# A change to a kernel

A Trainium2 kernel in raw Bass. Each change is traced through the code before it is run; then its result is given, and at the end why.

## The inputs

The reference program's inputs, by name, type and shape:

~~~text
L0_attn_x: float32 [2, 1024, 256]
L0_attn_Wqk: float32 [256, 256]
L0_attn_bqk: float32 [256]
L0_attn_Wv: float32 [256, 256]
L0_attn_bv: float32 [256]
L0_attn_Wu: float32 [256, 256]
L0_attn_bu: float32 [256]
L0_attn_Wo: float32 [256, 256]
L0_attn_bo: float32 [256]
L0_attn_ln_g: float32 [256]
L0_attn_ln_b: float32 [256]
L0_ffn_gate_w: float32 [8, 256]
L0_ffn_w1: float32 [8, 512, 256]
L0_ffn_w2: float32 [8, 256, 512]
L0_ffn_w3: float32 [8, 512, 256]
~~~

## The kernel

This version passes the check below. Parts that the changes do not touch are left out, as marked.

~~~python
import math
from contextlib import ExitStack
import concourse.bass as bass
from concourse import mybir
F32 = mybir.dt.float32
F16 = mybir.dt.float16
I32 = mybir.dt.int32
ALU = mybir.AluOpType
ACT = mybir.ActivationFunctionType
AX = mybir.AxisListType
P = 128
D = 256
KD = D // P
TOKENS = 2048
BATCHES = 2
TT = TOKENS // P
TB = TT // BATCHES
NP = TT // 2
HD = 16
E = 8
I = 512
IC = I // P
TOPK = 2
ST = TOPK * TOKENS // P + E - 1
PADS = ST - TOPK * TOKENS // P
WCOLS = 2 * KD * I + IC * D
W1, W3, W2 = 0, KD * I, 2 * KD * I
ROW = D + 2
AC = E + 4 * D
GATE, WU, WQ, WO = 0, E, E + D, E + 3 * D
SCALE = 64.0
K_SCALE = SCALE
V_SCALE = 2.0 * SCALE
KV_SCALE = 1.0 / K_SCALE
EPS = 1e-5
BIG = 1e30
CH = 4
XM = CH + (TT - CH) // 2
DVE_TURNED = (5, 9, 13)
DVE_LO = 13
POOL_COLS = W2 * 3 // 4
NEWTON = 3
ROUTE_WORDS = 3 * TT * E + 2 * TOPK * TT * E + 6 * TT + TOPK * TT + E * TT + 5 * E + E * E \
    + ST * (E - 1) + ST + PADS * E + PADS
RSQRT_OPS = 2 + 3 * NEWTON
def build(nc, x, wattn, wexp, params, bias_rows, out):
    ctx = ExitStack()
    with ctx:
        def sb(name, shape, dt=F32):
            return ctx.enter_context(nc.sbuf_tensor(name, shape, dt))
        def psum(name):
            return ctx.enter_context(nc.psum_tensor(name, [P, 512], F32))
        def sem(name):
            return ctx.enter_context(nc.semaphore(name))
        def view(base, start, shape, dt=F32):
            n = 1
            for s in shape:
                n *= s
            words = n if dt != F16 else n // 2
            v = base[:, start:start + words]
            if dt != F32:
                v = v.bitcast(dt)
            if len(shape) == 2:
                v = v.rearrange("p (a b) -> p a b", b=shape[1])
            if len(shape) == 3:
                v = v.rearrange("p (a b c) -> p a b c", b=shape[1], c=shape[2])
            return v
        regions = sb("regions", [P, (E + 2) * WCOLS])
        w16 = regions[:, 0:E * WCOLS].bitcast(F16).rearrange("p (e h c) -> p e h c", e=E, h=2)
        attn32 = view(regions, 9 * WCOLS, [KD * AC])
        wa16 = sb("wa16", [P, 2, KD * AC], F16)
        area = sb("area", [P, TT * D])
        xrow = sb("xrow", [P, TT, ROW])
        xT = sb("xT", [P, TT, 2 * KD, P], F16)
        uT = xT[:, :, :, :].rearrange("p t c i -> p (t c i)").bitcast(F32)
        kT = sb("kT", [P, TT, 2 * KD, P], F16)
        xn32 = kT[:, :, :, :].rearrange("p t c i -> p (t c i)").bitcast(F32).rearrange("p (t d) -> p t d", d=D)
        padrow = sb("padrow", [P, ROW])
        qv_bias = sb("qv_bias", [2, 2 * D])
        qv_bias32 = sb("qv_bias32", [2, 2 * D])
        qv_bias16 = sb("qv_bias16", [2, 2 * D], F16)
        row_no = sb("row_no", [2, 1])
        o_bias = sb("o_bias", [P, D])
        par = sb("par", [P, 3, KD])
        ident = sb("ident", [P, P], F16)
        strict = sb("strict", [P, P], F16)
        ones = sb("ones", [P, P], F16)
        kv_mask = sb("kv_mask", [P, P])
        rev = sb("rev", [P, E])
        before = sb("before", [P, E, E])
# ... lines 91 to 101 left out
        padslot = sb("padslot", [P, PADS], I32)
# ... lines 103 to 106 left out
        newton = sb("newton", [P, 2, TT])
        shift = sb("shift", [P, TT])
        kv32 = [view(area, 512 * r, [2 * D]) for r in range(CH)]
        krow = view(area, 2048, [CH, 2 * D], F16)
        n32 = view(area, 512, [2, D])
        n16 = view(area, 1024, [2, 2 * D], F16)
        yT = view(area, 1536, [KD, 2 * P])
        z32 = view(area, 2048, [KD * 2 * P])
        z16 = view(area, 2560, [2, KD * 2 * P], F16)
        fin = view(area, 3072, [2, D])
        stats2 = view(area, 3584, [2, 6])
        mv2 = view(area, 3600, [2, 2])
        rstd2 = view(area, 3608, [2])
        stage = regions[:, E * WCOLS:(E + 2) * WCOLS]
        xg = [view(stage, 256 * r, [2 * KD, P], F16) for r in range(4)]
        meta = [view(stage, 1024 + 4 * r, [2]) for r in range(4)]
        s32 = [view(stage, 1040 + 512 * r, [I]) for r in range(2)]
        h32 = [view(stage, 2064 + 512 * r, [I]) for r in range(2)]
        h16 = [view(stage, 3088 + 512 * r, [2, I], F16) for r in range(2)]
        ysb = [view(stage, 4112 + 256 * r, [D]) for r in range(2)]
        hT = [view(stage, 4624 + 512 * r, [2 * IC, P], F16) for r in range(2)]
        bank = [psum(f"bank{i}") for i in range(8)]
        ps_gate, ps_route, ps_total = bank[0], bank[1], bank[4]
        ps_qv, ps_kv = bank[2:4] + bank[6:8], bank[4:6]
        ps_x, ps_u = ps_qv, bank[0:2]
        ps_a, ps_b = bank[0:2], bank[2:4]
        ps_y = bank[4:6]
        ps_c0, ps_c1 = bank[6], bank[7]
        slots = nc.dram_tensor("slots", [ST * P, ROW], F32, kind="Internal").ap()
        x_first = sem("x_first")
        x_mid = sem("x_mid")
        x_last = sem("x_last")
        attn_loaded = sem("attn_loaded")
        bias_loaded = sem("bias_loaded")
        raw_loaded = [sem(f"raw_loaded{e}") for e in range(E)]
        pool_const = sem("pool_const")
        consts_ready = sem("consts_ready")
        log_scale_set = sem("log_scale_set")
        qv_bias_loaded = sem("qv_bias_loaded")
# ... lines 146 to 171 left out
        mask_ready = sem("mask_ready")
        totals_done = sem("totals_done")
        ranks_done = sem("ranks_done")
        gate_ready = sem("gate_ready")
        slot_ready = sem("slot_ready")
        scattered1 = [sem(f"scattered1_{g}") for g in range(TT // CH)]
        pads_scattered = sem("pads_scattered")
        gate2_placed = sem("gate2_placed")
        scattered2 = sem("scattered2")
        base_written = sem("base_written")
        qv_done = sem("qv_done")
        exps_ready = sem("exps_ready")
        kv32_ready = sem("kv32_ready")
        kh_ready = sem("kh_ready")
        kl_ready = sem("kl_ready")
        kT_done = sem("kT_done")
        kv_mm = sem("kv_mm")
        kvm_ready = sem("kvm_ready")
        kv_hi = sem("kv_hi")
# ... lines 191 to 193 left out
        hT_done = [sem(f"hT_done{r}") for r in range(2)]
        a_done = sem("a_done")
        b_done = sem("b_done")
        s_ready = sem("s_ready")
        h_ready = sem("h_ready")
        hh_ready = sem("hh_ready")
        hl_ready = sem("hl_ready")
        y_done = sem("y_done")
        y_ready = sem("y_ready")
        y_added = sem("y_added")
        u_done = sem("u_done")
        uT_ready = sem("uT_ready")
        gates_ready = sem("gates_ready")
        o_done = sem("o_done")
        c_stats = sem("c_stats")
        c_mv = sem("c_mv")
        c_rstd = sem("c_rstd")
        n_ready = sem("n_ready")
        nh_ready = sem("nh_ready")
        nl_ready = sem("nl_ready")
        nT_done = sem("nT_done")
        yT_ready = sem("yT_ready")
        z_ready = sem("z_ready")
        zh_ready = sem("zh_ready")
        zl_ready = sem("zl_ready")
        f_done = sem("f_done")
        fin_ready = sem("fin_ready")
        fin_added = sem("fin_added")
        held = sem("held")
        def wait(eng, semaphore, value):
            if not (isinstance(value, int) and value <= 0):
                eng.wait_ge(semaphore, value)
        def is_first(s):
            return isinstance(s, int) and s == 0
        def hold(eng, semaphore, value):
            eng.wait_ge(semaphore, value)
            eng.sem_inc(held, 1)
        x_tiles = x.rearrange("(t p) d -> p t d", p=P)
        out_pairs = out[0:TOKENS, :].rearrange("(i j p) d -> p i j d", j=2, p=P)
        slot_tiles = slots.rearrange("(s p) c -> p s c", p=P)
        slots16 = slots.bitcast(F16).rearrange("(s p) c -> s p c", p=P)
        xrow16 = xrow[:, :, 0:D].bitcast(F16)
        STEPS = [(2, NP // BATCHES + 1, 0), (NP // BATCHES + 1, NP + 1, 1)]
        TAIL = range(4 * (NP + 1), ST)
        block = ctx.enter_context(nc.Block())
        @block.sync
        def _(sp):
            sp.dma_start(view(area, 0, [CH, D]), x_tiles[:, 0:CH, :]).then_inc(x_first, 16)
            sp.dma_start(qv_bias[:], bias_rows[0:2 * D].partition_broadcast(2)).then_inc(qv_bias_loaded, 16)
            sp.dma_start(view(area, CH * D, [XM - CH, D]), x_tiles[:, CH:XM, :]).then_inc(x_mid, 16)
            sp.dma_start(view(area, XM * D, [TT - XM, D]), x_tiles[:, XM:TT, :]).then_inc(x_last, 16)
            sp.dma_start(attn32, wattn).then_inc(attn_loaded, 16)
            sp.dma_start(par[:], params).then_inc(bias_loaded, 16)
            sp.dma_start(o_bias[:], bias_rows[2 * D:3 * D].partition_broadcast(P)).then_inc(bias_loaded, 16)
            def load_expert(e):
                sp.dma_start(regions[:, (e + 2) * WCOLS:(e + 3) * WCOLS], wexp[e]).then_inc(raw_loaded[e], 16)
            for e in range(E - 1):
                load_expert(e)
            sp.wait_ge(attn_lo, 1 + KD)
            load_expert(E - 1)
            def transpose_k(g):
                sp.wait_ge(kl_ready, CH * (g + 1))
                sp.dma_start_transpose(kT[:, CH * g:CH * (g + 1), :, :].rearrange("p t c i -> p (t c) i"),
                                       krow[:, :, :].rearrange("p t d -> p (t d)")).then_inc(kT_done, 16)
            transpose_k(0)
            transpose_k(1)
            sp.dma_start(out[0:TOKENS, :], x).then_inc(base_written, 16)
            sp.wait_ge(consts_ready, 1)
            sp.dma_start(out[TOKENS:TOKENS + P, :], padrow[:, 0:D]).then_inc(base_written, 16)
            transpose_k(2)
            for g in range(TT // CH):
                sp.wait_ge(scattered1[g], 16 * CH)
            sp.wait_ge(pads_scattered, 16 * PADS)
            sp.wait_ge(scattered2, 16 * TT)
            sp.wait_ge(w_lo, E - 2)
            def load_x(t, r, first=False):
                if not first:
                    hold(sp, b_done, t - 3)
                sp.dma_start_transpose(
                    xg[r], slots16[bass.ds(t, 1), :, 0:2 * D].rearrange("a p c -> (a p) c")
                ).then_inc(xg_loaded[r], 16)
            def slot_step(t, r, first=False, more=True):
                r2 = r % 2
                hold(sp, hl_ready, t + 1)
                if not (first and r < 2):
                    hold(sp, y_done, t - 1)
                sp.dma_start_transpose(hT[r2], h16[r2][:, :, :].rearrange("p h i -> p (h i)")
                                       ).then_inc(hT_done[r2], 16)
                if more:
                    load_x(t + 3, (r + 3) % 4, first and r == 0)
                if not first:
                    hold(sp, y_added, 16 * (t - 3))
                sp.dma_start(meta[r], slot_tiles[:, bass.ds(t, 1), D:ROW].rearrange("p a c -> p (a c)")
                             ).then_inc(meta_loaded[r], 16)
            for r in range(3):
                load_x(r, r, True)
            transpose_k(3)
            for r in range(4):
                slot_step(r, r, first=True)
            with sp.Fori(1, NP + 1) as s:
                for r in range(4):
                    slot_step(4 * s + r, r)
            for t in TAIL:
                slot_step(t, t % 4, more=t + 3 < ST)
            sp.wait_ge(y_added, 16 * ST)
            sp.wait_ge(fin_added, 16 * NP)
        @block.gpsimd
        def _(pool):
            g = nc.gpsimd
            g.memset(ident[:], 0.0).then_inc(pool_const, 1)
            g.memset(strict[:], 1.0).then_inc(pool_const, 1)
            g.memset(kv_mask[:], KV_SCALE / (K_SCALE * V_SCALE)).then_inc(pool_const, 1)
            g.memset(before[:], 1.0).then_inc(pool_const, 1)
            g.memset(padrow[:], 0.0).then_inc(pool_const, 1)
            g.memset(ones[:], 1.0).then_inc(pool_const, 1)
            g.iota(rev[:], pattern=[[-1, E]], base=E, channel_multiplier=0,
                   allow_small_or_imprecise_dtypes=True).then_inc(pool_const, 1)
            g.iota(step128[:], pattern=[[P, TT]], base=0, channel_multiplier=0,
                   allow_small_or_imprecise_dtypes=True).then_inc(pool_const, 1)
            g.iota(tile_no[:], pattern=[[1, ST]], base=0, channel_multiplier=0,
                   allow_small_or_imprecise_dtypes=True).then_inc(pool_const, 1)
            g.iota(pad_no[:], pattern=[[P, PADS]], base=0, channel_multiplier=1,
                   allow_small_or_imprecise_dtypes=True).then_inc(pool_const, 1)
            g.iota(xrow[:, :, D:D + 1].bitcast(I32), pattern=[[P, TT], [0, 1]], base=0,
                   channel_multiplier=1).then_inc(pool_const, 1)
            g.iota(row_no[:], pattern=[[0, 1]], base=0, channel_multiplier=1,
                   allow_small_or_imprecise_dtypes=True).then_inc(pool_const, 1)
            pool.wait_ge(pool_const, 12)
            g.affine_select(out=ident[:], in_=ident[:], compare_op=ALU.not_equal, fill=1.0, base=0,
                            pattern=[[-1, P]], channel_multiplier=1).then_inc(pool_const, 1)
            g.affine_select(out=strict[:], in_=strict[:], compare_op=ALU.is_gt, fill=0.0, base=0,
                            pattern=[[1, P]], channel_multiplier=-1).then_inc(pool_const, 1)
            g.affine_select(out=before[:], in_=before[:], compare_op=ALU.is_gt, fill=0.0, base=0,
                            pattern=[[1, E], [-1, E]], channel_multiplier=0).then_inc(pool_const, 1)
            blocks = kv_mask[:, :].rearrange("p (g d) -> p g d", d=HD)
            g.affine_select(out=blocks, in_=blocks, compare_op=ALU.is_ge, fill=0.0, base=0,
                            pattern=[[-HD, P // HD], [0, HD]], channel_multiplier=1).then_inc(pool_const, 1)
            g.iota(padrow[:, D:D + 1].bitcast(I32), pattern=[[0, 1]], base=TOKENS,
                   channel_multiplier=1).then_inc(pool_const, 1)
            pool.wait_ge(pool_const, 17)
            g.affine_select(out=blocks, in_=blocks, compare_op=ALU.is_ge, fill=0.0, base=HD - 1,
                            pattern=[[HD, P // HD], [0, HD]], channel_multiplier=-1).then_inc(consts_ready, 1)
            pool.wait_ge(qv_bias_loaded, 16)
            g.tensor_scalar(qv_bias[:, 0:D], qv_bias[:, 0:D], SCALE, SCALE, ALU.mult, ALU.add
                            ).then_inc(bias_scaled, 1)
            g.tensor_scalar(qv_bias[:, D:2 * D], qv_bias[:, D:2 * D], SCALE, None, ALU.mult
                            ).then_inc(bias_scaled, 1)
            for t in range(DVE_LO):
                pool.wait_ge(xh_ready, t + 1)
                g.tensor_tensor(xrow16[:, t, D:2 * D], xn32[:, t, :], xrow16[:, t, 0:D],
                                ALU.subtract).then_inc(xl_ready, 1)
            pool.wait_ge(bias_hi, 1)
            g.tensor_scalar(qv_bias32[:], qv_bias16[:], row_no[:, 0:1], None, ALU.mult).then_inc(bias_lo, 1)
            pool.wait_ge(bias_lo, 1)
            g.tensor_tensor(qv_bias16[:], qv_bias[:], qv_bias32[:], ALU.subtract).then_inc(bias_lo, 1)
            pool.wait_ge(w_scaled, 1)
            g.tensor_tensor(w16[:, 0, 1, 0:POOL_COLS], regions[:, 2 * WCOLS:2 * WCOLS + POOL_COLS],
                            w16[:, 0, 0, 0:POOL_COLS], ALU.subtract).then_inc(w_lo_pool, 1)
            def scatter(index, row):
                return g.indirect_dma_start(slots, bass.IndirectOffsetOnAxis(ap=index, axis=0), row, None)
            pool.wait_ge(slot_ready, 1)
            pool.wait_ge(xl_ready, DVE_LO)
            pool.wait_ge(xl_dve, TT - DVE_LO)
            pool.wait_ge(gate_ready, 2)
            for t in range(TT):
                scatter(slot[:, 0, t:t + 1], xrow[:, t, :]).then_inc(scattered1[t // CH], 16)
            pool.wait_ge(slot_ready, 2)
            for c in range(PADS):
                scatter(padslot[:, c:c + 1], padrow[:]).then_inc(pads_scattered, 16)
            for c in range(TT // CH):
                pool.wait_ge(gate2_placed, c + 1)
                for t in range(CH * c, CH * (c + 1)):
                    scatter(slot[:, 1, t:t + 1], xrow[:, t, :]).then_inc(scattered2, 16)
            def add_expert(t, r, r2):
                hold(pool, y_ready, t + 1)
                g.indirect_dma_start(out, bass.IndirectOffsetOnAxis(ap=meta[r][:, 0:1].bitcast(I32), axis=0),
                                     ysb[r2], None, compute_op=ALU.add).then_inc(y_added, 16)
                pool.wait_ge(y_added, 16 * (t + 1))
            def add_attention(p):
                hold(pool, fin_ready, p + 1)
                g.dma_start(out_pairs[:, bass.ds(p, 1), :, :].rearrange("p a j d -> p (a j) d"), fin,
                            accum_op=ALU.add).then_inc(fin_added, 16)
                pool.wait_ge(fin_added, 16 * (p + 1))
            def step(s):
                add_expert(4 * s, 0, 0)
                add_expert(4 * s + 1, 1, 1)
                if not is_first(s):
                    add_attention(s - 1)
                add_expert(4 * s + 2, 2, 0)
                add_expert(4 * s + 3, 3, 1)
            pool.wait_ge(base_written, 32)
            step(0)
            step(1)
            for lo, hi, b in STEPS:
                with pool.Fori(lo, hi) as s:
                    step(s)
            for t in TAIL:
                add_expert(t, t % 4, t % 2)
        @block.scalar
        def _(act):
            a = nc.scalar
            act.wait_ge(log_scale_set, 1)
            a.activation(warm[:], log_scale[:], ACT.Exp).then_inc(warm_done, 1)
            act.wait_ge(bias_scaled, 2)
            a.activation(qv_bias16[:], qv_bias[:], ACT.Copy).then_inc(bias_hi, 1)
            def x_hi(t):
                act.wait_ge(xn_ready, t + 1)
                a.activation(xrow16[:, t, 0:D], xn32[:, t, :], ACT.Copy).then_inc(xh_ready, 1)
            def xT_out(t):
                act.wait_ge(x_turned, t + 1)
                a.activation(xT[:, t, :, :].rearrange("p c i -> p (c i)"), ps_x[t % CH][:],
                             ACT.Copy).then_inc(xT_act, 1)
            act.wait_ge(shift_ready, 1)
            for t in range(CH):
                a.activation(xn32[:, t, :], view(area, t * D, [D]), ACT.Identity, bias=shift[:, t:t + 1],
                             scale=rstd[:, t:t + 1]).then_inc(xn_ready, 1)
                x_hi(t)
            for t in range(CH):
                xT_out(t)
            act.wait_ge(attn_loaded, 16)
            a.activation(wa16[:, 0, :], attn32, ACT.Copy, scale=SCALE).then_inc(attn_hi, 1)
            x_hi(CH)
            x_hi(CH + 1)
# ... lines 417 to 423 left out
            def raw(e):
                return regions[:, (e + 2) * WCOLS:(e + 3) * WCOLS]
            def hi(e):
                act.wait_ge(raw_loaded[e], 16)
                a.activation(w16[:, e, 0, :], raw(e), ACT.Copy, scale=SCALE).then_inc(w_hi, 1)
            hi(0)
            act.wait_ge(w_hi, 1)
            part = raw(0)[:, 0:POOL_COLS]
            a.activation(part, part, ACT.Copy, scale=SCALE).then_inc(w_scaled, 1)
            act.wait_ge(gap_ready, 1)
            a.activation(gate2[:], gap_in[:], ACT.Exp, scale=1.0 / SCALE).then_inc(gexp_ready, 1)
            hi(1)
            def exps(i):
                for r in range(CH):
# ... lines 438 to 442 left out
                    a.activation(kv32[r][:, 0:D], ps_qv[r][:, 0:D], ACT.Exp, bias=log_scale[:, 0:1],
                                 scale=1.0 / SCALE).then_inc(exps_ready, 1)
                    a.activation(kv32[r][:, D:2 * D], ps_qv[r][:, D:2 * D], ACT.Tanh, scale=0.5 / SCALE
                                 ).then_inc(exps_ready, 1)
            def halves(i, tiles=range(CH)):
                if i > 0:
                    act.wait_ge(kT_done, 16 * i)
                for r in tiles:
                    t = CH * i + r
                    act.wait_ge(kv32_ready, 2 * (t + 1))
                    a.activation(krow[:, r, 0:D], kv32[r][:, 0:D], ACT.Copy, bias=-SCALE
                                 ).then_inc(kh_ready, 1)
                    a.activation(kv32[r][:, 0:D], kv32[r][:, 0:D], ACT.Copy, bias=-SCALE
                                 ).then_inc(kh_ready, 1)
            def kv_halves(b):
                act.wait_ge(kvm_ready, 2 * (b + 1))
                a.activation(kv16[:, b, 0, :], kvm[:, :, :].rearrange("p c d -> p (c d)"), ACT.Copy
                             ).then_inc(kv_hi, 1)
            def u_out(p):
                act.wait_ge(u_done, p + 1)
                if p == 0:
                    act.wait_ge(bias_loaded, 32)
                for c in range(KD):
                    a.activation(uT[:, (p * KD + c) * 2 * P:(p * KD + c + 1) * 2 * P],
                                 ps_u[p % 2][:, c * 2 * P:(c + 1) * 2 * P], ACT.Identity,
                                 bias=par[:, 0, c:c + 1], scale=1.0 / SCALE).then_inc(uT_ready, 1)
            exps(0)
            halves(0, range(2))
# ... lines 471 to 500 left out
            kv_halves(1)
            def silu(t, r2):
                act.wait_ge(a_done, t + 1)
                wait(act, h_ready, t - 1)
                a.activation(s32[r2], ps_a[r2][:], ACT.Silu, scale=1.0 / SCALE).then_inc(s_ready, 1)
            def h_hi(t, r2, visit2):
                act.wait_ge(h_ready, t + 1)
                wait(act, hT_done[r2], 16 * visit2)
                a.activation(h16[r2][:, 0, :], h32[r2], ACT.Copy).then_inc(hh_ready, 1)
            def y_out(t, r, r2, visit):
                act.wait_ge(y_done, t + 1)
                act.wait_ge(meta_loaded[r], 16 * (visit + 1))
                wait(act, y_added, 16 * (t - 1))
                a.activation(ysb[r2], ps_y[r2][:, 0:D], ACT.Copy, scale=meta[r][:, 1:2]
                             ).then_inc(y_ready, 1)
            def u_gates(p):
                pair = uT[:, bass.ds(p * KD * 2 * P, KD * 2 * P)]
                if is_first(p):
                    act.wait_ge(uT_ready, KD * NP)
                a.activation(pair, pair, ACT.Silu).then_inc(gates_ready, 1)
            def n_hi(p):
                act.wait_ge(n_ready, 2 * (p + 1))
                if is_first(p):
                    act.wait_ge(kT_done, 16 * (TT // CH))
                wait(act, nT_done, p)
                a.activation(n16[:, :, 0:D], n32, ACT.Copy).then_inc(nh_ready, 1)
            def y_norm(p):
                act.wait_ge(nT_done, p + 1)
                wait(act, z_ready, p)
                for c in range(KD):
                    a.activation(yT[:, c, :], ps_c0[:, c * 2 * P:(c + 1) * 2 * P], ACT.Identity,
                                 bias=par[:, 2, c:c + 1], scale=par[:, 1, c:c + 1]).then_inc(yT_ready, 1)
            def z_hi(p):
                act.wait_ge(z_ready, p + 1)
                wait(act, f_done, p)
                a.activation(z16[:, 0, :], z32, ACT.Copy).then_inc(zh_ready, 1)
            def step(s, b):
                t = 4 * s
                p = None if is_first(s) else s - 1
                silu(t, 0)
                h_hi(t, 0, 2 * s)
                if p is not None:
                    u_gates(p)
                    y_out(t - 2, 2, 0, s - 1)
                silu(t + 1, 1)
                if p is not None:
                    n_hi(p)
                h_hi(t + 1, 1, 2 * s)
                if p is not None:
                    y_out(t - 1, 3, 1, s - 1)
                silu(t + 2, 0)
                h_hi(t + 2, 0, 2 * s + 1)
                y_out(t, 0, 0, s)
                if p is not None:
                    y_norm(p)
                    z_hi(p)
                silu(t + 3, 1)
                h_hi(t + 3, 1, 2 * s + 1)
                y_out(t + 1, 1, 1, s)
# ... lines 560 to 572 left out
        def _(dve):
            v = nc.vector
            v.memset(log_scale[:], math.log(SCALE) - 1.0).then_inc(log_scale_set, 1)
            def rsqrt(y, var, ve, sq, eps, done, call):
                n = [RSQRT_OPS * call]
                def link(instruction):
                    n[0] = n[0] + 1
                    instruction.then_inc(done, 1)
                    dve.wait_ge(done, n[0])
# ... lines 582 to 588 left out
            def norm(t0, n, call):
                for t in range(t0, t0 + n):
                    if t == CH:
                        dve.wait_ge(x_mid, 16)
                    if t == XM:
                        dve.wait_ge(x_last, 16)
                    v.bn_stats(stats[:, t, :], area[:, t * D:(t + 1) * D]).then_inc(st_done, 1)
                for t in range(t0, t0 + n):
                    dve.wait_ge(st_done, t + 1)
# ... lines 598 to 603 left out
            def rows(t0, n):
                for t in range(t0, t0 + n):
                    v.tensor_scalar(xn32[:, t, :], area[:, t * D:(t + 1) * D], rstd[:, t:t + 1], shift[:, t:t + 1],
                                    ALU.mult, ALU.add).then_inc(xn_ready, 1)
            def attn_part(chunks, c0, c1):
                def cols(u):
                    return u.rearrange("p (k c) -> p k c", c=AC)[:, chunks, c0:c1]
                v.scalar_tensor_tensor(cols(wa16[:, 1, :]), cols(attn32), SCALE, cols(wa16[:, 0, :]),
                                       ALU.mult, ALU.subtract).then_inc(attn_lo, 1)
            def x_lo_dve(t):
                dve.wait_ge(xh_ready, t + 1)
                v.tensor_tensor(xrow16[:, t, D:2 * D], xn32[:, t, :], xrow16[:, t, 0:D],
                                ALU.subtract).then_inc(xl_dve, 1)
            def xT_out_dve(t):
                dve.wait_ge(x_turned, t + 1)
                v.tensor_copy(xT[:, t, :, :].rearrange("p c i -> p (c i)"), ps_x[t % CH][:]
                              ).then_inc(xT_dve, 1)
# ... lines 621 to 633 left out
            def expert_lo(e):
                dve.wait_ge(w_hi, e + 1)
                v.scalar_tensor_tensor(w16[:, e, 1, :], regions[:, (e + 2) * WCOLS:(e + 3) * WCOLS], SCALE,
                                       w16[:, e, 0, :], ALU.mult, ALU.subtract).then_inc(w_lo, 1)
            def k_map(t):
                r = t % CH
                dve.wait_ge(exps_ready, 2 * t + 2)
                v.scalar_tensor_tensor(kv32[r][:, 0:D], kv32[r][:, 0:D], SCALE, ps_qv[r][:, 0:D],
                                       ALU.min, ALU.max).then_inc(kv32_ready, 1)
            def v_map(t):
                r = t % CH
                dve.wait_ge(exps_ready, 2 * t + 2)
                v.scalar_tensor_tensor(kv32[r][:, D:2 * D], kv32[r][:, D:2 * D], 1.0,
                                       ps_qv[r][:, D:2 * D], ALU.add, ALU.mult).then_inc(kv32_ready, 1)
            def kv_maps(i):
                for t in range(CH * i, CH * (i + 1)):
                    k_map(t)
                    v_map(t)
            at = [TT * D - ROUTE_WORDS]
            def tmp(shape):
                n = 1
                for s in shape:
                    n *= s
                at[0] += n
                return view(area, at[0] - n, shape)
            count = [0]
            def chain(instruction, meanwhile=None, t=0):
                count[0] += 1
                instruction.then_inc(route_step, 1)
                if meanwhile:
                    meanwhile(t)
                dve.wait_ge(route_step, count[0])
# ... lines 666 to 677 left out
            def per_tile(u):
                return u.unsqueeze(2).broadcast_to([P, TT, E])
            def per_expert(u):
                return u.unsqueeze(1).broadcast_to([P, TT, E])
            dve.wait_ge(consts_ready, 1)
            dve.wait_ge(scores_done, TT)
            sc = ps_gate[:, 0:TT * E].rearrange("p (t e) -> p t e", e=E)
# ... lines 685 to 690 left out
            chain(v.tensor_reduce(second, sc2, AX.X, ALU.max))
            v.tensor_tensor(gap_in[:], second, first, ALU.subtract).then_inc(gap_ready, 1)
            chain(v.tensor_tensor(hit2, sc2, per_tile(second), ALU.is_equal))
            chain(v.tensor_tensor(pick, hit2, per_expert(rev[:]), ALU.mult))
            chain(v.tensor_reduce(i2, pick, AX.X, ALU.max))
            chain(v.tensor_tensor(hit2, per_expert(rev[:]), per_tile(i2), ALU.is_equal))
            v.tensor_tensor(m16[:], hit1, hit2, ALU.add).then_inc(mask_ready, 1)
            def first_expert_rest(_):
                dve.wait_ge(w_hi, 1)
                v.scalar_tensor_tensor(w16[:, 0, 1, POOL_COLS:WCOLS],
                                       regions[:, 2 * WCOLS + POOL_COLS:3 * WCOLS], SCALE,
                                       w16[:, 0, 0, POOL_COLS:WCOLS], ALU.mult, ALU.subtract
                                       ).then_inc(w_lo_0, 1)
            dve.wait_ge(gexp_ready, 1)
            chain(v.tensor_scalar(ge1, gate2[:], SCALE, SCALE, ALU.mult, ALU.add))
            chain(v.reciprocal(gap, ge1))
            v.tensor_copy(xrow[:, :, D + 1:D + 2], gap.unsqueeze(2)).then_inc(gate_ready, 1)
            v.tensor_tensor(gate2[:], gate2[:], gap, ALU.mult).then_inc(gate_ready, 1)
            dve.wait_ge(totals_done, 1)
# ... lines 710 to 731 left out
            chain(v.tensor_reduce(padn, padf, AX.X, ALU.add))
            v.tensor_tensor(padslot[:], padn, pad_no[:], ALU.add).then_inc(slot_ready, 1)
            chain(v.tensor_tensor(end, base, tiles, ALU.add), k_map, 2)
            chain(v.tensor_tensor(expf, end[:, 0:E - 1].unsqueeze(1).broadcast_to([P, ST, E - 1]),
# ... lines 736 to 738 left out
            def k_lo(i):
                for r in range(CH):
                    t = CH * i + r
                    dve.wait_ge(kh_ready, 2 * (t + 1))
                    v.tensor_tensor(krow[:, r, D:2 * D], kv32[r][:, 0:D], krow[:, r, 0:D],
                                    ALU.subtract).then_inc(kl_ready, 1)
            def kv_blocks(b):
                dve.wait_ge(kv_mm, TB * (b + 1))
                if b > 0:
                    dve.wait_ge(kv_ready, b)
                for c in range(KD):
                    v.tensor_tensor(kvm[:, c, :], ps_kv[c][:, 0:P], kv_mask[:], ALU.mult
                                    ).then_inc(kvm_ready, 1)
            def kv_lo(b):
                dve.wait_ge(kv_hi, b + 1)
                v.tensor_tensor(kv16[:, b, 1, :], kvm[:, :, :].rearrange("p c d -> p (c d)"),
                                kv16[:, b, 0, :], ALU.subtract).then_inc(kv_ready, 1)
            def second_gates(c):
                dve.wait_ge(scattered1[c], 16 * CH)
                v.tensor_copy(xrow[:, CH * c:CH * (c + 1), D + 1:D + 2],
                              gate2[:, CH * c:CH * (c + 1)].unsqueeze(2)).then_inc(gate2_placed, 1)
            v_map(3)
            expert_lo(1)
            k_lo(0)
            expert_lo(2)
            kv_maps(1)
            expert_lo(3)
            k_lo(1)
            for c in range(3):
# ... lines 768 to 780 left out
            kv_lo(1)
            def h_mul(t, r2):
                dve.wait_ge(b_done, t + 1)
                dve.wait_ge(s_ready, t + 1)
                wait(dve, hh_ready, t - 1)
                v.scalar_tensor_tensor(h32[r2], ps_b[r2][:], 1.0 / SCALE, s32[r2],
                                       ALU.mult, ALU.mult).then_inc(h_ready, 1)
            def h_lo(t, r2):
                dve.wait_ge(hh_ready, t + 1)
                v.tensor_tensor(h16[r2][:, 1, :], h32[r2], h16[r2][:, 0, :], ALU.subtract
                                ).then_inc(hl_ready, 1)
            def center(p):
# ... lines 793 to 795 left out
                for j in range(2):
                    v.bn_stats(stats2[:, j, :], ps_c1[:, j * D:(j + 1) * D]).then_inc(c_stats, 1)
                for j in range(2):
                    hold(dve, c_stats, 2 * p + j + 1)
# ... lines 800 to 806 left out
            def n_lo(p):
                dve.wait_ge(nh_ready, p + 1)
                v.tensor_tensor(n16[:, :, D:2 * D], n32, n16[:, :, 0:D], ALU.subtract
                                ).then_inc(nl_ready, 1)
            def z_mul(p):
                dve.wait_ge(yT_ready, 2 * (p + 1))
                dve.wait_ge(gates_ready, p + 1)
                v.tensor_tensor(z32, yT[:, :, :].rearrange("p c t -> p (c t)"),
                                uT[:, bass.ds(p * KD * 2 * P, KD * 2 * P)], ALU.mult).then_inc(z_ready, 1)
            def z_lo(p):
                dve.wait_ge(zh_ready, p + 1)
                v.tensor_tensor(z16[:, 1, :], z32, z16[:, 0, :], ALU.subtract).then_inc(zl_ready, 1)
            def finish(p):
                dve.wait_ge(f_done, p + 1)
                wait(dve, fin_added, 16 * p)
                v.scalar_tensor_tensor(fin, ps_c1[:, :].rearrange("p (j d) -> p j d", d=D), 1.0 / SCALE,
                                       o_bias[:].unsqueeze(1).broadcast_to([P, 2, D]),
                                       ALU.mult, ALU.add).then_inc(fin_ready, 1)
            def step(s, b):
                t = 4 * s
                p = None if is_first(s) else s - 1
                h_mul(t, 0)
                h_lo(t, 0)
                if p is not None:
                    center(p)
                h_mul(t + 1, 1)
                h_lo(t + 1, 1)
                if p is not None:
                    n_lo(p)
                h_mul(t + 2, 0)
                h_lo(t + 2, 0)
                if p is not None:
                    z_mul(p)
                    z_lo(p)
                h_mul(t + 3, 1)
                h_lo(t + 3, 1)
                if p is not None:
                    finish(p)
            dve.wait_ge(w_lo, E - 1)
            step(0, 0)
            step(1, 0)
            for lo, hi, b in STEPS:
                with dve.Fori(lo, hi) as s:
                    step(s, b)
            for t in TAIL:
                h_mul(t, t % 2)
                h_lo(t, t % 2)
        @block.tensor
        def _(pe):
            mm = nc.tensor.matmul
            PASSES = ((0, 0), (0, 1), (1, 0))
            def turn_x(t):
                if t < DVE_LO:
                    pe.wait_ge(xl_ready, t + 1)
                else:
                    pe.wait_ge(xl_dve, t + 1 - DVE_LO)
                if t >= CH:
# ... lines 864 to 868 left out
            def wait_xT(t):
                if t in DVE_TURNED:
                    pe.wait_ge(xT_dve, DVE_TURNED.index(t) + 1)
                else:
                    pe.wait_ge(xT_act, t + 1 - sum(u < t for u in DVE_TURNED))
            def score(t):
                wait_xT(t)
                for k in range(KD):
                    for n, (w, d) in enumerate(PASSES):
                        last = mm(ps_gate[:, t * E:(t + 1) * E], xT[:, t, KD * d + k, :],
                                  wa16[:, w, k * AC + GATE:k * AC + GATE + E],
                                  start=(k == 0 and n == 0), stop=(k == KD - 1 and n == 2))
                last.then_inc(scores_done, 1)
            pe.wait_ge(consts_ready, 1)
            for t in range(TT):
                turn_x(t)
# ... lines 885 to 890 left out
            def qv(t):
                r = t % CH
                wait(pe, kv32_ready, 2 * (t + 1 - CH))
                mm(ps_qv[r][:], ones[0:2, :], qv_bias16[:], start=True, stop=False)
                for k in range(KD):
                    for n, (w, d) in enumerate(PASSES):
                        last = mm(ps_qv[r][:], xT[:, t, KD * d + k, :],
                                  wa16[:, w, k * AC + WQ:k * AC + WQ + 2 * D],
                                  start=False, stop=(k == KD - 1 and n == 2))
                last.then_inc(qv_done, 1)
# ... lines 901 to 954 left out
            def expert_of(t):
                return pe.value_load(tile_expert[0:1, bass.ds(t, 1)], min_val=0, max_val=E - 1)
# ... lines 957 to 989 left out
            def turn(p):
                pe.wait_ge(nl_ready, p + 1)
                wait(pe, yT_ready, 2 * p)
                for c in range(KD):
                    for j in range(2):
                        for w in range(2):
                            last = mm(ps_c0[:, c * 2 * P + j * P:c * 2 * P + (j + 1) * P],
                                      n16[:, j, w * D + c * P:w * D + (c + 1) * P], ident[:],
                                      start=(w == 0), stop=(w == 1))
                last.then_inc(nT_done, 1)
            def project(p):
# ... lines 1001 to 1009 left out
                last.then_inc(f_done, 1)
            def step(s, b):
                t = 4 * s
                p = None if is_first(s) else s - 1
                hidden(t, 0, 0, s)
                if p is not None:
                    down(t - 2, 0, 2 * s - 1)
                    if is_first(p):
                        pe.wait_ge(kT_done, 16 * (TT // CH))
                        pe.wait_ge(kv_ready, BATCHES)
                    q_kv(p, b)
                hidden(t + 1, 1, 1, s)
                if p is not None:
                    down(t - 1, 1, 2 * s - 1)
                hidden(t + 2, 2, 0, s)
                down(t, 0, 2 * s)
                if p is not None:
                    turn(p)
                hidden(t + 3, 3, 1, s)
                down(t + 1, 1, 2 * s)
                if p is not None:
                    project(p)
# ... lines 1032 to 1034 left out
            pe.wait_ge(w_lo, E - 1)
            pe.wait_ge(uT_ready, 2 * NP)
            step(0, 0)
            step(1, 0)
# ... lines 1039 to 1046 left out
def kernel(**inputs):
# ... lines 1048 to 1050 left out
    def get(name):
        return np.ascontiguousarray(inputs["L0_" + name])
# ... lines 1053 to 1056 left out
    def chunks(w):
        e, k, m = w.shape
        return w.reshape(e, k // P, P, m).transpose(0, 2, 1, 3).reshape(e, P, k // P * m)
    wexp = np.concatenate([chunks(get("ffn_w1").transpose(0, 2, 1)), chunks(get("ffn_w3").transpose(0, 2, 1)),
                           chunks(get("ffn_w2").transpose(0, 2, 1))], axis=2)
    params = np.stack([get(n).reshape(KD, P).T for n in ("attn_bu", "attn_ln_g", "attn_ln_b")], axis=1)
    bias_rows = np.concatenate([get("attn_bqk"), get("attn_bv"), get("attn_bo")])
    arrays = {"x": x.reshape(TOKENS, D), "wattn": wattn, "wexp": wexp, "params": params,
              "bias_rows": bias_rows}
    arrays = {n: np.ascontiguousarray(a) for n, a in arrays.items()}
    nc = bacc.Bacc("TRN2", target_bir_lowering=False, num_devices=1)
    args = [nc.dram_tensor(n, a.shape, mybir.dt.from_np(a.dtype), kind="ExternalInput").ap()
            for n, a in arrays.items()]
    out = nc.dram_tensor("out", (TOKENS + P, D), F32, kind="ExternalOutput").ap()
    build(nc, *args, out)
    r = run_bass_kernel_spmd(nc, [arrays], core_ids=[0])
    return r.results[0]["out"][0:TOKENS].reshape(shape)
~~~

## The check

Each version is built for the chip and then run in the instruction-level simulator with its race detector on. The run must end, and the outputs must be finite and agree with the reference within bounds. A version can fail by a data race, a semaphore race, a deadlock, NaN or inf, wrong values, a read of memory that it has not written, or a refusal by the build. The simulator fills memory that was never written with NaN and refuses most reads of bytes that still belong to an earlier tile.

## Change 1, to the kernel above

~~~diff
--- before.py
+++ after.py
@@ -75,7 +75,8 @@
         uT = xT[:, :, :, :].rearrange("p t c i -> p (t c i)").bitcast(F32)
         kT = sb("kT", [P, TT, 2 * KD, P], F16)
         xn32 = kT[:, :, :, :].rearrange("p t c i -> p (t c i)").bitcast(F32).rearrange("p (t d) -> p t d", d=D)
-        padrow = sb("padrow", [P, ROW])
+        padrow = sb("padrow", [P, D + 2 * PADS])
+        second_row = sb("second_row", [P, TT], I32)
         qv_bias = sb("qv_bias", [2, 2 * D])
         qv_bias32 = sb("qv_bias32", [2, 2 * D])
         qv_bias16 = sb("qv_bias16", [2, 2 * D], F16)
@@ -113,7 +114,6 @@
         yT = view(area, 1536, [KD, 2 * P])
         z32 = view(area, 2048, [KD * 2 * P])
         z16 = view(area, 2560, [2, KD * 2 * P], F16)
-        fin = view(area, 3072, [2, D])
         stats2 = view(area, 3584, [2, 6])
         mv2 = view(area, 3600, [2, 2])
         rstd2 = view(area, 3608, [2])
@@ -124,6 +124,9 @@
         h32 = [view(stage, 2064 + 512 * r, [I]) for r in range(2)]
         h16 = [view(stage, 3088 + 512 * r, [2, I], F16) for r in range(2)]
         ysb = [view(stage, 4112 + 256 * r, [D]) for r in range(2)]
+        ysb += [view(area, 3072 + 256 * r, [D]) for r in range(2)]
+        xb = xrow[:, :, :].rearrange("p t d -> p (t d)")[:, 0:TT * D]
+        parts = [view(regions, TT * D * k, [TT * D]) for k in range(TOPK)]
         hT = [view(stage, 4624 + 512 * r, [2 * IC, P], F16) for r in range(2)]
         bank = [psum(f"bank{i}") for i in range(8)]
         ps_gate, ps_route, ps_total = bank[0], bank[1], bank[4]
@@ -133,6 +136,7 @@
         ps_y = bank[4:6]
         ps_c0, ps_c1 = bank[6], bank[7]
         slots = nc.dram_tensor("slots", [ST * P, ROW], F32, kind="Internal").ap()
+        chosen = nc.dram_tensor("chosen", [ST * P, D], F32, kind="Internal").ap()
         x_first = sem("x_first")
         x_mid = sem("x_mid")
         x_last = sem("x_last")
@@ -178,7 +182,6 @@
         pads_scattered = sem("pads_scattered")
         gate2_placed = sem("gate2_placed")
         scattered2 = sem("scattered2")
-        base_written = sem("base_written")
         qv_done = sem("qv_done")
         exps_ready = sem("exps_ready")
         kv32_ready = sem("kv32_ready")
@@ -200,7 +203,12 @@
         hl_ready = sem("hl_ready")
         y_done = sem("y_done")
         y_ready = sem("y_ready")
-        y_added = sem("y_added")
+        y_placed = [sem(f"y_placed{r}") for r in range(4)]
+        x_back = sem("x_back")
+        xb_ready = sem("xb_ready")
+        part_loaded = [[sem(f"part_loaded{k}_{g}") for g in range(4)] for k in range(TOPK)]
+        sum_ready = sem("sum_ready")
+        parts_added = sem("parts_added")
         u_done = sem("u_done")
         uT_ready = sem("uT_ready")
         gates_ready = sem("gates_ready")
@@ -218,7 +226,7 @@
         zl_ready = sem("zl_ready")
         f_done = sem("f_done")
         fin_ready = sem("fin_ready")
-        fin_added = sem("fin_added")
+        out_stored = sem("out_stored")
         held = sem("held")
         def wait(eng, semaphore, value):
             if not (isinstance(value, int) and value <= 0):
@@ -229,7 +237,11 @@
             eng.wait_ge(semaphore, value)
             eng.sem_inc(held, 1)
         x_tiles = x.rearrange("(t p) d -> p t d", p=P)
-        out_pairs = out[0:TOKENS, :].rearrange("(i j p) d -> p i j d", j=2, p=P)
+        out_tiles = out.rearrange("(t p) d -> p t d", p=P)
+        chosen_tiles = [chosen[TOKENS * k:TOKENS * (k + 1), :].rearrange("(t p) d -> p t d", p=P)
+                        for k in range(TOPK)]
+        def fin(p):
+            return uT[:, bass.ds(p * KD * 2 * P, KD * 2 * P)]
         slot_tiles = slots.rearrange("(s p) c -> p s c", p=P)
         slots16 = slots.bitcast(F16).rearrange("(s p) c -> s p c", p=P)
         xrow16 = xrow[:, :, 0:D].bitcast(F16)
@@ -257,14 +269,12 @@
                                        krow[:, :, :].rearrange("p t d -> p (t d)")).then_inc(kT_done, 16)
             transpose_k(0)
             transpose_k(1)
-            sp.dma_start(out[0:TOKENS, :], x).then_inc(base_written, 16)
-            sp.wait_ge(consts_ready, 1)
-            sp.dma_start(out[TOKENS:TOKENS + P, :], padrow[:, 0:D]).then_inc(base_written, 16)
             transpose_k(2)
             for g in range(TT // CH):
                 sp.wait_ge(scattered1[g], 16 * CH)
             sp.wait_ge(pads_scattered, 16 * PADS)
             sp.wait_ge(scattered2, 16 * TT)
+            sp.dma_start(xb.rearrange("p (t d) -> p t d", d=D), x_tiles).then_inc(x_back, 16)
             sp.wait_ge(w_lo, E - 2)
             def load_x(t, r, first=False):
                 if not first:
@@ -272,7 +282,7 @@
                 sp.dma_start_transpose(
                     xg[r], slots16[bass.ds(t, 1), :, 0:2 * D].rearrange("a p c -> (a p) c")
                 ).then_inc(xg_loaded[r], 16)
-            def slot_step(t, r, first=False, more=True):
+            def slot_step(t, visit, r, first=False, more=True):
                 r2 = r % 2
                 hold(sp, hl_ready, t + 1)
                 if not (first and r < 2):
@@ -282,21 +292,30 @@
                 if more:
                     load_x(t + 3, (r + 3) % 4, first and r == 0)
                 if not first:
-                    hold(sp, y_added, 16 * (t - 3))
+                    hold(sp, y_placed[r], 16 * visit)
                 sp.dma_start(meta[r], slot_tiles[:, bass.ds(t, 1), D:ROW].rearrange("p a c -> p (a c)")
                              ).then_inc(meta_loaded[r], 16)
             for r in range(3):
                 load_x(r, r, True)
             transpose_k(3)
             for r in range(4):
-                slot_step(r, r, first=True)
+                slot_step(r, 0, r, first=True)
             with sp.Fori(1, NP + 1) as s:
                 for r in range(4):
-                    slot_step(4 * s + r, r)
+                    slot_step(4 * s + r, s, r)
             for t in TAIL:
-                slot_step(t, t % 4, more=t + 3 < ST)
-            sp.wait_ge(y_added, 16 * ST)
-            sp.wait_ge(fin_added, 16 * NP)
+                slot_step(t, t // 4, t % 4, more=t + 3 < ST)
+            for r in range(4):
+                sp.wait_ge(y_placed[r], 16 * ((ST + 3 - r) // 4))
+            for g in range(4):
+                for k in range(TOPK):
+                    sp.dma_start(parts[k][:, CH * g * D:CH * (g + 1) * D].rearrange("p (t d) -> p t d", d=D),
+                                 chosen_tiles[k][:, CH * g:CH * (g + 1), :]).then_inc(part_loaded[k][g], 16)
+            for p in range(NP):
+                sp.wait_ge(sum_ready, p + 1)
+                sp.dma_start(out_tiles[:, 2 * p:2 * p + 2, :], fin(p).rearrange("p (j d) -> p j d", d=D)
+                             ).then_inc(out_stored, 16)
+            sp.wait_ge(out_stored, 16 * NP)
         @block.gpsimd
         def _(pool):
             g = nc.gpsimd
@@ -328,9 +347,10 @@
             blocks = kv_mask[:, :].rearrange("p (g d) -> p g d", d=HD)
             g.affine_select(out=blocks, in_=blocks, compare_op=ALU.is_ge, fill=0.0, base=0,
                             pattern=[[-HD, P // HD], [0, HD]], channel_multiplier=1).then_inc(pool_const, 1)
-            g.iota(padrow[:, D:D + 1].bitcast(I32), pattern=[[0, 1]], base=TOKENS,
+            g.iota(second_row[:], pattern=[[P, TT]], base=TOKENS, channel_multiplier=1).then_inc(pool_const, 1)
+            g.iota(padrow[:, D:D + 2 * PADS].bitcast(I32).rearrange("p (c w) -> p c w", w=2)[:, :, 0:1], pattern=[[P, PADS], [0, 1]], base=TOPK * TOKENS,
                    channel_multiplier=1).then_inc(pool_const, 1)
-            pool.wait_ge(pool_const, 17)
+            pool.wait_ge(pool_const, 18)
             g.affine_select(out=blocks, in_=blocks, compare_op=ALU.is_ge, fill=0.0, base=HD - 1,
                             pattern=[[HD, P // HD], [0, HD]], channel_multiplier=-1).then_inc(consts_ready, 1)
             pool.wait_ge(qv_bias_loaded, 16)
@@ -359,36 +379,24 @@
                 scatter(slot[:, 0, t:t + 1], xrow[:, t, :]).then_inc(scattered1[t // CH], 16)
             pool.wait_ge(slot_ready, 2)
             for c in range(PADS):
-                scatter(padslot[:, c:c + 1], padrow[:]).then_inc(pads_scattered, 16)
+                scatter(padslot[:, c:c + 1], padrow[:, 2 * c:2 * c + ROW]).then_inc(pads_scattered, 16)
             for c in range(TT // CH):
-                pool.wait_ge(gate2_placed, c + 1)
+                pool.wait_ge(gate2_placed, 2 * (c + 1))
                 for t in range(CH * c, CH * (c + 1)):
                     scatter(slot[:, 1, t:t + 1], xrow[:, t, :]).then_inc(scattered2, 16)
-            def add_expert(t, r, r2):
+            pool.wait_ge(x_back, 16)
+            for t in range(TT):
+                g.tensor_tensor(xb[:, t * D:(t + 1) * D], xb[:, t * D:(t + 1) * D], o_bias[:], ALU.add
+                                ).then_inc(xb_ready, 1)
+            def place(t, r):
                 hold(pool, y_ready, t + 1)
-                g.indirect_dma_start(out, bass.IndirectOffsetOnAxis(ap=meta[r][:, 0:1].bitcast(I32), axis=0),
-                                     ysb[r2], None, compute_op=ALU.add).then_inc(y_added, 16)
-                pool.wait_ge(y_added, 16 * (t + 1))
-            def add_attention(p):
-                hold(pool, fin_ready, p + 1)
-                g.dma_start(out_pairs[:, bass.ds(p, 1), :, :].rearrange("p a j d -> p (a j) d"), fin,
-                            accum_op=ALU.add).then_inc(fin_added, 16)
-                pool.wait_ge(fin_added, 16 * (p + 1))
-            def step(s):
-                add_expert(4 * s, 0, 0)
-                add_expert(4 * s + 1, 1, 1)
-                if not is_first(s):
-                    add_attention(s - 1)
-                add_expert(4 * s + 2, 2, 0)
-                add_expert(4 * s + 3, 3, 1)
-            pool.wait_ge(base_written, 32)
-            step(0)
-            step(1)
-            for lo, hi, b in STEPS:
-                with pool.Fori(lo, hi) as s:
-                    step(s)
+                g.indirect_dma_start(chosen, bass.IndirectOffsetOnAxis(ap=meta[r][:, 0:1].bitcast(I32), axis=0),
+                                     ysb[r], None).then_inc(y_placed[r], 16)
+            with pool.Fori(0, NP + 1) as s:
+                for r in range(4):
+                    place(4 * s + r, r)
             for t in TAIL:
-                add_expert(t, t % 4, t % 2)
+                place(t, t % 4)
         @block.scalar
         def _(act):
             a = nc.scalar
@@ -510,8 +518,8 @@
             def y_out(t, r, r2, visit):
                 act.wait_ge(y_done, t + 1)
                 act.wait_ge(meta_loaded[r], 16 * (visit + 1))
-                wait(act, y_added, 16 * (t - 1))
-                a.activation(ysb[r2], ps_y[r2][:, 0:D], ACT.Copy, scale=meta[r][:, 1:2]
+                wait(act, y_placed[r], 16 * visit)
+                a.activation(ysb[r], ps_y[r2][:, 0:D], ACT.Copy, scale=meta[r][:, 1:2]
                              ).then_inc(y_ready, 1)
             def u_gates(p):
                 pair = uT[:, bass.ds(p * KD * 2 * P, KD * 2 * P)]
@@ -755,6 +763,8 @@
                                 kv16[:, b, 0, :], ALU.subtract).then_inc(kv_ready, 1)
             def second_gates(c):
                 dve.wait_ge(scattered1[c], 16 * CH)
+                v.tensor_copy(xrow[:, CH * c:CH * (c + 1), D:D + 1].bitcast(I32),
+                              second_row[:, CH * c:CH * (c + 1)].unsqueeze(2)).then_inc(gate2_placed, 1)
                 v.tensor_copy(xrow[:, CH * c:CH * (c + 1), D + 1:D + 2],
                               gate2[:, CH * c:CH * (c + 1)].unsqueeze(2)).then_inc(gate2_placed, 1)
             v_map(3)
@@ -818,9 +828,9 @@
                 v.tensor_tensor(z16[:, 1, :], z32, z16[:, 0, :], ALU.subtract).then_inc(zl_ready, 1)
             def finish(p):
                 dve.wait_ge(f_done, p + 1)
-                wait(dve, fin_added, 16 * p)
-                v.scalar_tensor_tensor(fin, ps_c1[:, :].rearrange("p (j d) -> p j d", d=D), 1.0 / SCALE,
-                                       o_bias[:].unsqueeze(1).broadcast_to([P, 2, D]),
+                if is_first(p):
+                    dve.wait_ge(xb_ready, TT)
+                v.scalar_tensor_tensor(fin(p), ps_c1[:, :], 1.0 / SCALE, xb[:, bass.ds(p * 2 * D, 2 * D)],
                                        ALU.mult, ALU.add).then_inc(fin_ready, 1)
             def step(s, b):
                 t = 4 * s
@@ -851,6 +861,14 @@
             for t in TAIL:
                 h_mul(t, t % 2)
                 h_lo(t, t % 2)
+            dve.wait_ge(fin_ready, NP)
+            for p in range(NP):
+                for k in range(TOPK):
+                    dve.wait_ge(part_loaded[k][p // 2], 16)
+                both = [parts[k][:, 2 * p * D:2 * (p + 1) * D] for k in range(TOPK)]
+                v.tensor_tensor(both[0], both[0], both[1], ALU.add).then_inc(parts_added, 1)
+                dve.wait_ge(parts_added, p + 1)
+                v.tensor_tensor(fin(p), fin(p), both[0], ALU.add).then_inc(sum_ready, 1)
         @block.tensor
         def _(pe):
             mm = nc.tensor.matmul
@@ -1067,7 +1085,7 @@
     nc = bacc.Bacc("TRN2", target_bir_lowering=False, num_devices=1)
     args = [nc.dram_tensor(n, a.shape, mybir.dt.from_np(a.dtype), kind="ExternalInput").ap()
             for n, a in arrays.items()]
-    out = nc.dram_tensor("out", (TOKENS + P, D), F32, kind="ExternalOutput").ap()
+    out = nc.dram_tensor("out", (TOKENS, D), F32, kind="ExternalOutput").ap()
     build(nc, *args, out)
     r = run_bass_kernel_spmd(nc, [arrays], core_ids=[0])
     return r.results[0]["out"][0:TOKENS].reshape(shape)
~~~

### Trace

1. The diff in order, with ST = 39, PADS = 7, NP = 8.
- `padrow` grows from 258 to 270 words; `second_row` [P,16] I32 is new.
- The `fin` view at area 3072..3584 goes; `ysb` gains two buffers there; `xb` is the first 4096 words of `xrow`; `parts` are `regions` words 0..8192.
- DRAM `chosen` [4992,256] is new.
- `base_written`, `y_added` and `fin_added` go; `y_placed`, `x_back`, `xb_ready`, `part_loaded`, `sum_ready`, `parts_added` and `out_stored` come.
- `fin(p)` becomes a `uT` slice; `out_tiles` and `chosen_tiles` are new.
- SP: the base writes go, an x reload comes, `slot_step` takes `visit`, and part loads and stores end the queue.
- Pool: two iotas, a wait of 18, sliding pad rows, `gate2_placed` doubled, bias adds, and `place` in one loop.
- ACT `y_out`, DVE `second_gates` and `finish`, and a DVE tail change; `out` shrinks to TOKENS rows.

2. Pad rows. Do overlapping windows carry the right index and gate? Window c is `padrow[:, 2 * c:2 * c + ROW]`. Its word D is column 256+2c, holding 4096+128c+p; its word D+1 is column 257+2c, still the memset zero. For c = 6 the window is 12..270, the exact width. The x part of window 6 includes earlier indices in columns 256..267. As F16 halves, 4096..4991 are bit patterns 0x1000..0x137F with zero upper halves, so small finite numbers. The expert output is finite and is multiplied by gate 0. The memset is ordered by `pool.wait_ge(pool_const, 12)`.

3. Constant count. After 12 come ident, strict, before, blocks, `second_row` and `padrow`: 18, matching `pool.wait_ge(pool_const, 18)`. `consts_ready` follows it, and DVE waits `consts_ready` in routing, so `second_row` is written before `second_gates`. Pool's pad scatters follow the same 18.

4. Second indices. `dve.wait_ge(scattered1[c], 16 * CH)` lets the first scatter finish before column D changes. Two increments per c give 2, 4, 6, 8; Pool waits `2 * (c + 1)`. VectorE is FIFO, and the two copies write different columns. In the integer copies all values are below 4096, hence exact. First choices use rows 0..2047, second 2048..4095, pads 4096..4991: every row of `chosen` is named once.

5. The x reload into `xrow`. SP has waited for all `scattered1`, `pads_scattered` and `scattered2`, so scatter reads are complete. The second-gate writes precede those scatters. PE turning of `xrow16` precedes `scores_done`, then routing and the scatters. Slicing 4096 of the 4128 contiguous words is in bounds.

6. The added Pool adds: `g.tensor_tensor(xb..., o_bias[:], ALU.add)`. Both inputs are SBUF fp32, legal on GpSimd. `pool.wait_ge(x_back, 16)` closes xb. Who orders `o_bias`? It is a SP DMA counted by `bias_loaded`; Pool never waits on that. The Trainium skill's DMA page says completion is not FIFO per issuing engine, so `x_back` alone proves nothing. The printed wait on it is in ACT `u_out(0)`: `act.wait_ge(bias_loaded, 32)`. Before issuing x_back, SP passes `transpose_k(2)`, i.e. `kl_ready` 12, which needs ACT `halves(2)`. If `u_out(0)` comes before `halves(2)` on ACT, the read is ordered. Those ACT calls and u_proj are left out, so this stays unresolved, neither a proven race nor a proven order.

7. Expert buffers. ysb[2] and ysb[3] take area 3072..3584. `krow` and `z16` end at 3072; `stats2` starts at 3584. ROUTE_WORDS is 1631, so routing temporaries run 2465..4096 and overlap; the first ysb[2] write follows `y_done` 3, behind PE, `h_ready` and thus DVE after routing. Closed.

8. `place` counts. Pool runs s = 0..8, t = 0..35, then 36..38. For t = 4 (r = 0, visit 1), ACT waits `y_placed[0]` 16 before overwriting ysb[0]; SP waits 16 before replacing meta[0]. For t = 18 (r = 2, visit 4) both wait 64. For t = 38 both need 144, with the tail's ACT calls left out. Can two DMAs share one count? The next scatter of r needs `y_ready`, which needs ACT past `y_placed[r]`, so no. Final counts are (42, 41, 40, 39)//4 = 10, 10, 10, 9, the numbers of tiles. The loaded meta is ordered through ACT's `meta_loaded` wait and `y_ready`.

9. Does anything cycle? Pool needs x_back before placing; SP issues it before any slot step and without a `y_placed` wait. Slot t needs only slot t-4 placed. No cycle there.

10. `finish`. The `uT` slice p was last read by `z_mul(p)` on DVE, and `f_done` follows `z_ready`; `u_gates(p)` wrote earlier. `dve.wait_ge(xb_ready, TT)` runs in Python-level step 1 with p = 0 and covers all 16 adds. The [P,512] shapes agree, with one PSUM input. The removed `fin_added` wait protected a shared buffer; now each p has its own 512 words. Reuse of ps_c1 by PE rests on left-out lines.

11. Part loads over weights. Words 0..8192 are experts 0, 1 and part of 2. All `y_placed` counts imply all `y_ready`, then `y_done` through t = 38, so all weight matmuls are finished. All rows of `chosen` have landed, closing the DRAM reads.

12. DVE tail. `fin_ready` 8 covers eight finishes. Pair p = 7 uses tiles 14 and 15, group 3, matching `part_loaded[k][p // 2]`. `parts_added` p+1 separates the dependent adds. SP waits `sum_ready` p+1 per store and `out_stored` 128 last. x, bias, attention and both experts each enter once. Pads are never read.

13. Space grows by 112 bytes per partition; several allocations are left out, so no total can be formed. Semaphores grow by 14.

14. The main open point is the early read of `o_bias`, a possible race resting on left-out ACT order. The riskiest other access, the weight overwrite by `parts`, is closed by the four final `y_placed` waits. Every other printed line closes, so the forecast is a pass, with a data race as the leading alternative.

Verdict before the run: it passes the check (chance of passing: 70 in 100).

### Result

The version passed the check. It also gave the right result on a Trainium2 chip.

## Why change 1 passed

A near version failed with a data race:

~~~text
RaceCondition: Single-core race (core 0)
WRITE(chosen) without proper synchronization with prior op WRITE(chosen) that updates y_placed3 to 144, but this WRITE only waited on y_placed3 >= 128. Both are SDMA packets (numbered per (queue, engine) ring, over the whole run, in the order their producers registered them): prior is packet #74 on SWDGE queue 0 (qPoolDynamic) engine 8; current is packet #75 on SWDGE queue 0 (qPoolDynamic) engine 8: same ring (engine 8), but no packet from #74 up to (not including) #75 carries DMB or WB, and a bit on the later packet itself orders nothing before it. Remedy: DMB or WB on the earlier packet (or  [cut]
[cut]
~~~

From that version to this one:

~~~diff
--- before.py
+++ after.py
@@ -76,5 +76,5 @@
         kT = sb("kT", [P, TT, 2 * KD, P], F16)
         xn32 = kT[:, :, :, :].rearrange("p t c i -> p (t c i)").bitcast(F32).rearrange("p (t d) -> p t d", d=D)
-        padrow = sb("padrow", [P, ROW])
+        padrow = sb("padrow", [P, D + 2 * PADS])
         second_row = sb("second_row", [P, TT], I32)
         qv_bias = sb("qv_bias", [2, 2 * D])
@@ -137,5 +137,5 @@
         ps_c0, ps_c1 = bank[6], bank[7]
         slots = nc.dram_tensor("slots", [ST * P, ROW], F32, kind="Internal").ap()
-        chosen = nc.dram_tensor("chosen", [TOPK * TOKENS + P, D], F32, kind="Internal").ap()
+        chosen = nc.dram_tensor("chosen", [ST * P, D], F32, kind="Internal").ap()
         x_first = sem("x_first")
         x_mid = sem("x_mid")
@@ -349,5 +349,5 @@
                             pattern=[[-HD, P // HD], [0, HD]], channel_multiplier=1).then_inc(pool_const, 1)
             g.iota(second_row[:], pattern=[[P, TT]], base=TOKENS, channel_multiplier=1).then_inc(pool_const, 1)
-            g.iota(padrow[:, D:D + 1].bitcast(I32), pattern=[[0, 1]], base=TOPK * TOKENS,
+            g.iota(padrow[:, D:D + 2 * PADS].bitcast(I32).rearrange("p (c w) -> p c w", w=2)[:, :, 0:1], pattern=[[P, PADS], [0, 1]], base=TOPK * TOKENS,
                    channel_multiplier=1).then_inc(pool_const, 1)
             pool.wait_ge(pool_const, 18)
@@ -380,5 +380,5 @@
             pool.wait_ge(slot_ready, 2)
             for c in range(PADS):
-                scatter(padslot[:, c:c + 1], padrow[:]).then_inc(pads_scattered, 16)
+                scatter(padslot[:, c:c + 1], padrow[:, 2 * c:2 * c + ROW]).then_inc(pads_scattered, 16)
             for c in range(TT // CH):
                 pool.wait_ge(gate2_placed, 2 * (c + 1))
@@ -1086,5 +1086,5 @@
     args = [nc.dram_tensor(n, a.shape, mybir.dt.from_np(a.dtype), kind="ExternalInput").ap()
             for n, a in arrays.items()]
-    out = nc.dram_tensor("out", (TOKENS + P, D), F32, kind="ExternalOutput").ap()
+    out = nc.dram_tensor("out", (TOKENS, D), F32, kind="ExternalOutput").ap()
     build(nc, *args, out)
     r = run_bass_kernel_spmd(nc, [arrays], core_ids=[0])
~~~

The weakest place is `place`. The old `add_expert` ended with `pool.wait_ge(y_added, 16 * (t + 1))`, which put each scatter after the previous one. `place` orders a scatter only behind those four or more tiles earlier, through ACT's in-order `wait(act, y_placed[r], 16 * visit)`, so a scatter may overlap the three before it, which have other `r`. That is sound only if scatters that may overlap share no row of `chosen`.

The `padrow` iota keeps it right: `pattern=[[P, PADS], [0, 1]], base=TOPK * TOKENS` gives column c, partition p the index 4096 + 128c + p, and `padrow[:, 2 * c:2 * c + ROW]` puts that index in word D. First choices take rows 0..2047, second choices 2048..4095, pads 4096..4991. These are all 4992 rows of `ST * P`, once each.

In the near version every pad column carried 4096 + p, so 896 pad slots shared 128 rows. Its message names two WRITEs to `chosen`. The prior one takes `y_placed3` to 144, the ninth scatter of r = 3, t = 35. The current one had waited only for 128, as ACT does for t = 35. It is likely t = 36; the message does not name it.

The rule is in the message and the DMA page: the same ring does not order two writes. Pad rows are never read back, so harm to the chip's output from the near version is unlikely; not run.

The trace in hindsight. The forecast was right. Step 4 holds the deciding fact, "every row of `chosen` is named once", but never uses it. Step 8 tests only scatters of one `r`, and no step asks what replaced the removed `y_added` wait between consecutive scatters. Step 14 names the `parts` overwrite as the riskiest other access instead.

Step 6 is false in "`x_back` alone proves nothing". By the DMA page both loads span 128 partitions, so k = 16, and each engine's `x_back` increment lands after its earlier writes, `o_bias` included. The simulator pass shows no race reported there. Step 6's ACT order, the tail of step 8 and the `ps_c1` reuse in step 10 rested on left-out lines. The other numbers recount correctly.

To carry over. When a change drops the wait between successive indirect scatters into one DRAM tensor, check that all their indices, padding rows included, are distinct across the scatters that may overlap, and that the tensor has a row for each.
